# Start-up phase rework: SP placed under the manual schedule, input loads split and reordered, and first-batch key work moved into the prologue

A Trainium2 kernel in Tile, reviewed for correctness before it was run.

## The reference

~~~python
import numpy as np
import jax
import jax.numpy as jnp
def _softmax(x, axis=-1):
    return jax.nn.softmax(x, axis=axis)
def _gelu(x):
    return jax.nn.gelu(x, approximate=True)
def _silu(x):
    return jax.nn.silu(x)
def _sigmoid(x):
    return jax.nn.sigmoid(x)
def _layernorm(x, axis=-1, eps=1e-05):
    m = jnp.mean(x, axis=axis, keepdims=True)
    v = jnp.var(x, axis=axis, keepdims=True)
    return (x - m) / jnp.sqrt(v + eps)
def _scatter_add(tgt, idx, src, axis=0):
    return tgt.at[idx].add(src)
def _segment_sum(src, seg, n):
    return jax.ops.segment_sum(src, seg, n)
kernel_name = 'mk_flamingo_gated_d1_seqx_r4_56dd21'
def setup_inputs(seed: int=0):
    np.random.seed(seed)
    _w = jnp.asarray
    def _rec_inputs():
        import jax
        import jax.numpy as jnp
        _rk = jax.random.key(seed)
        x = -0.0003929 + 0.9999 * jax.random.normal(jax.random.fold_in(_rk, 1), (4, 512, 256), jnp.float32)
        _lenS = 512 - jax.random.randint(jax.random.fold_in(_rk, 7), (4,), 0, max(1, 512 // 4) + 1, jnp.int32)
        _lenS2 = 1601 - jax.random.randint(jax.random.fold_in(_rk, 8), (4,), 0, max(1, 1601 // 4) + 1, jnp.int32)
        _ctx_768P = jax.random.normal(jax.random.fold_in(_rk, 11), (4, 16, 192), jnp.float32)
        _ctx_768c = jax.random.dirichlet(jax.random.fold_in(_rk, 511), 0.3 * jnp.ones((16,), jnp.float32), (4, 1601))
        _ctx_768t = jnp.einsum('bsk,bkd->bsd', _ctx_768c, _ctx_768P)
        _ctx_768t = _ctx_768t * jax.lax.rsqrt(jnp.mean(jnp.square(_ctx_768t)) + 1e-12) * 0.953939
        ctx_768 = -0.00055796 + 0.999787 * (_ctx_768t + 0.3 * jax.random.normal(jax.random.fold_in(_rk, 611), (4, 1601, 192), jnp.float32))
        _g = jax.random.normal(jax.random.fold_in(_rk, 9001), (2, 1), jnp.float32)
        _g = jnp.sign(_g) * jnp.maximum(jnp.abs(_g), 1.0) + (_g == 0) * 1.0
        g_xattn = _g[0]
        g_ffn = _g[1]
        return (x, ctx_768, g_xattn, g_ffn)
    x, ctx_768, g_xattn, g_ffn = _rec_inputs()
    def _L0_xattn_setup():
        import jax, jax.numpy as jnp
        import numpy as np
        IMAGE_DIM = 256
        TEXT_DIM = 192
        NUM_HEADS = 16
        HEAD_DIM = IMAGE_DIM // NUM_HEADS
        key = jax.random.key(seed)
        ks = jax.random.split(key, 14)
        B, N, M = (4, 1024, 128)
        s_img = 1.0 / np.sqrt(IMAGE_DIM)
        s_txt = 1.0 / np.sqrt(TEXT_DIM)
        s_ff = 1.0 / np.sqrt(2 * IMAGE_DIM)
        return {'x': jax.random.normal(ks[0], (B, N, IMAGE_DIM), jnp.float32), 'y': jax.random.normal(ks[1], (B, M, TEXT_DIM), jnp.float32), 'Wq': jax.random.normal(ks[2], (IMAGE_DIM, IMAGE_DIM), jnp.float32) * s_img, 'bq': jax.random.normal(ks[3], (IMAGE_DIM,), jnp.float32) * s_img, 'Wk': jax.random.normal(ks[4], (TEXT_DIM, IMAGE_DIM), jnp.float32) * s_txt, 'bk': jax.random.normal(ks[5], (IMAGE_DIM,), jnp.float32) * s_txt, 'Wv': jax.random.normal(ks[6], (TEXT_DIM, IMAGE_DIM), jnp.float32) * s_txt, 'bv': jax.random.normal(ks[7], (IMAGE_DIM,), jnp.float32) * s_txt, 'W1': jax.random.normal(ks[8], (IMAGE_DIM, 2 * IMAGE_DIM), jnp.float32) * s_img, 'b1': jax.random.normal(ks[9], (2 * IMAGE_DIM,), jnp.float32) * s_img, 'W2': jax.random.normal(ks[10], (2 * IMAGE_DIM, IMAGE_DIM), jnp.float32) * s_ff, 'b2': jax.random.normal(ks[11], (IMAGE_DIM,), jnp.float32) * s_ff}
    _L0_xattn_all = _L0_xattn_setup()
    _L0_xattn_in = {k: v for k, v in _L0_xattn_all.items() if k in ('Wq', 'bq', 'Wk', 'bk', 'Wv', 'bv', 'W1', 'b1', 'W2', 'b2')}
    del _L0_xattn_all
    def _L0_ffn_setup():
        import jax, jax.numpy as jnp
        import numpy as np
        B, S, H, I, E_ROUTED, TOP_K = (8, 512, 256, 512, 8, 2)
        def _expert(x, Wg, Wu, Wd):
            return jax.nn.silu(x @ Wg.T) * (x @ Wu.T) @ Wd.T
        key = jax.random.key(seed)
        ks = jax.random.split(key, 9)
        s = 0.02
        return {'x': jax.random.normal(ks[0], (B, S, H), dtype=jnp.float32), 'Wg_s': jax.random.normal(ks[1], (I, H), dtype=jnp.float32) * s, 'Wu_s': jax.random.normal(ks[2], (I, H), dtype=jnp.float32) * s, 'Wd_s': jax.random.normal(ks[3], (H, I), dtype=jnp.float32) * s, 'Wg': jax.random.normal(ks[4], (E_ROUTED, I, H), dtype=jnp.float32) * s, 'Wu': jax.random.normal(ks[5], (E_ROUTED, I, H), dtype=jnp.float32) * s, 'Wd': jax.random.normal(ks[6], (E_ROUTED, H, I), dtype=jnp.float32) * s, 'Wr': jax.random.normal(ks[7], (E_ROUTED, H), dtype=jnp.float32) * s, 'rb': jnp.zeros((E_ROUTED,), dtype=jnp.float32)}
    _L0_ffn_all = _L0_ffn_setup()
    _L0_ffn_in = {k: v for k, v in _L0_ffn_all.items() if k in ('Wg_s', 'Wu_s', 'Wd_s', 'Wg', 'Wu', 'Wd', 'Wr', 'rb')}
    del _L0_ffn_all
    return {'x': x, 'ctx_768': ctx_768, 'g_xattn': g_xattn, 'g_ffn': g_ffn, 'L0_xattn_Wq': _L0_xattn_in['Wq'], 'L0_xattn_bq': _L0_xattn_in['bq'], 'L0_xattn_Wk': _L0_xattn_in['Wk'], 'L0_xattn_bk': _L0_xattn_in['bk'], 'L0_xattn_Wv': _L0_xattn_in['Wv'], 'L0_xattn_bv': _L0_xattn_in['bv'], 'L0_xattn_W1': _L0_xattn_in['W1'], 'L0_xattn_b1': _L0_xattn_in['b1'], 'L0_xattn_W2': _L0_xattn_in['W2'], 'L0_xattn_b2': _L0_xattn_in['b2'], 'L0_ffn_Wg_s': _L0_ffn_in['Wg_s'], 'L0_ffn_Wu_s': _L0_ffn_in['Wu_s'], 'L0_ffn_Wd_s': _L0_ffn_in['Wd_s'], 'L0_ffn_Wg': _L0_ffn_in['Wg'], 'L0_ffn_Wu': _L0_ffn_in['Wu'], 'L0_ffn_Wd': _L0_ffn_in['Wd'], 'L0_ffn_Wr': _L0_ffn_in['Wr'], 'L0_ffn_rb': _L0_ffn_in['rb']}
def reference(x, ctx_768, g_xattn, g_ffn, L0_xattn_Wq, L0_xattn_bq, L0_xattn_Wk, L0_xattn_bk, L0_xattn_Wv, L0_xattn_bv, L0_xattn_W1, L0_xattn_b1, L0_xattn_W2, L0_xattn_b2, L0_ffn_Wg_s, L0_ffn_Wu_s, L0_ffn_Wd_s, L0_ffn_Wg, L0_ffn_Wu, L0_ffn_Wd, L0_ffn_Wr, L0_ffn_rb):
    import jax
    import jax.numpy as jnp
    def _L0_xattn_ref(x, y, Wq, bq, Wk, bk, Wv, bv, W1, b1, W2, b2):
        import jax, jax.numpy as jnp
        import numpy as np
        IMAGE_DIM = 256
        TEXT_DIM = 192
        NUM_HEADS = 16
        HEAD_DIM = IMAGE_DIM // NUM_HEADS
        B, N, _ = x.shape
        M = y.shape[1]
        q = (x @ Wq + bq).reshape(B, N, NUM_HEADS, HEAD_DIM)
        k = (y @ Wk + bk).reshape(B, M, NUM_HEADS, HEAD_DIM)
        v = (y @ Wv + bv).reshape(B, M, NUM_HEADS, HEAD_DIM)
        scale = 1.0 / np.sqrt(HEAD_DIM)
        scores = jnp.einsum('bnhd,bmhd->bhnm', q, k) * scale
        attn = jax.nn.softmax(scores, axis=-1)
        out = jnp.einsum('bhnm,bmhd->bnhd', attn, v).reshape(B, N, IMAGE_DIM)
        h = jax.nn.relu(out @ W1 + b1)
        return h @ W2 + b2
    def _L0_ffn_ref(x, Wg_s, Wu_s, Wd_s, Wg, Wu, Wd, Wr, rb):
        import jax, jax.numpy as jnp
        import numpy as np
        B, S, H, I, E_ROUTED, TOP_K = (8, 512, 256, 512, 8, 2)
        def _expert(x, Wg, Wu, Wd):
            return jax.nn.silu(x @ Wg.T) * (x @ Wu.T) @ Wd.T
        shared = _expert(x, Wg_s, Wu_s, Wd_s)
        logits = jnp.einsum('bsh,eh->bse', x, Wr) + rb
        probs = jax.nn.sigmoid(logits)
        scores, idx = jax.lax.top_k(probs, TOP_K)
        cw = (jax.nn.one_hot(idx, E_ROUTED, dtype=x.dtype) * scores[..., None]).sum(-2)
        out = shared
        for e in range(E_ROUTED):
            out = out + cw[..., e:e + 1] * _expert(x, Wg[e], Wu[e], Wd[e])
        return out
    x = x + jnp.tanh(g_xattn[0]) * _L0_xattn_ref(_layernorm(x, axis=-1), ctx_768, L0_xattn_Wq, L0_xattn_bq, L0_xattn_Wk, L0_xattn_bk, L0_xattn_Wv, L0_xattn_bv, L0_xattn_W1, L0_xattn_b1, L0_xattn_W2, L0_xattn_b2)
    x = x + jnp.tanh(g_ffn[0]) * _L0_ffn_ref(_layernorm(x, axis=-1), L0_ffn_Wg_s, L0_ffn_Wu_s, L0_ffn_Wd_s, L0_ffn_Wg, L0_ffn_Wu, L0_ffn_Wd, L0_ffn_Wr, L0_ffn_rb)
    return x
_drawn_inputs = setup_inputs
def setup_inputs(seed=0):
    import zlib
    import numpy as np
    out = dict(_drawn_inputs(seed))
    spreads = {'L0_ffn_rb': (0.0, 0.8)}
    factors = {'L0_xattn_bq': 8.0,
     'L0_xattn_bk': 64.0,
     'L0_ffn_Wg': 3.174,
     'L0_ffn_Wu': 3.135,
     'L0_ffn_Wd': 3.135,
     'L0_ffn_Wr': 3.669,
     'L0_ffn_Wg_s': 3.177,
     'L0_ffn_Wu_s': 2.908,
     'L0_ffn_Wd_s': 2.914}
    for name, (base, spread) in spreads.items():
        noise = np.random.default_rng([zlib.crc32(name.encode()), seed]).standard_normal(out[name].shape)
        drawn = base * np.exp(spread * noise) if base else spread * noise
        out[name] = jnp.asarray(drawn.astype(out[name].dtype))
    for name, factor in factors.items():
        out[name] = (out[name] * factor).astype(out[name].dtype)
    return out
~~~

## The kernel before

This version passed the check below.

~~~python
from contextlib import ExitStack
import concourse.bass as bass
import concourse.tile as tile
from concourse import mybir
from concourse.masks import make_identity, make_upper_triangular
from concourse._compat import with_exitstack
FP = mybir.dt.float32
AF = mybir.ActivationFunctionType
ALU = mybir.AluOpType
AX = mybir.AxisListType
PSUM = bass.MemoryType.PSUM
P = 128
EPS = 1e-5
HD = 16
HS = 32
HPG = P // HS
TOP = 2
I32 = mybir.dt.int32
U32 = mybir.dt.uint32
@with_exitstack
def kernel_body(
    ctx: ExitStack,
    tc: tile.TileContext,
    x: bass.AP,
    ctxT: bass.AP,
    gates: bass.AP,
    wq: bass.AP,
    bq: bass.AP,
    wk: bass.AP,
    bk: bass.AP,
    wv: bass.AP,
    bv: bass.AP,
    w1: bass.AP,
    b1: bass.AP,
    w2: bass.AP,
    b2: bass.AP,
    wgT: bass.AP,
    wuT: bass.AP,
    wdT: bass.AP,
    wrT: bass.AP,
    rb: bass.AP,
    sel: bass.AP,
    order: bass.AP,
    out: bass.AP,
):
    nc = tc.nc
    B, D, M = ctxT.shape
    NT, H = x.shape
    S = NT // B
    NTB = S // P
    G = wq.shape[1] // P
    NG = B * G
    NH = G * HPG
    KC = D // 2
    NKT = -(-M // P)
    NCH = 4
    CH = -(-M // NCH)
    chunks = [(c * CH, min(CH, M - c * CH)) for c in range(NCH)]
    NW = M // S
    assert S == NTB * P and NW * S < M and M - NW * S <= P and NTB * NW + 1 == NKT
    ktiles = [(t * P, min(P, M - t * P)) for t in range(NKT)]
    NE = wgT.shape[0]
    NR = NE - 1
    I = wgT.shape[2]
    NI = I // P
    NF = w1.shape[1] // P
    SCALE = 1.0 / HD**0.5
    const = ctx.enter_context(tc.tile_pool(name="const", bufs=1))
    resid = ctx.enter_context(tc.tile_pool(name="resid", bufs=1))
    ident = const.tile([P, P], FP, name="ident")
    make_identity(nc, ident)
    eps_t = const.tile([P, 1], FP, name="eps_t")
    nc.vector.memset(eps_t, EPS)
    xs = []
    for b in range(B):
        xb = resid.tile([P, NTB, H], FP, name=f"xb{b}")
        xs.append(xb)
    def load_x(b):
        nc.sync.dma_start(
            out=xs[b], in_=x[b * S : (b + 1) * S, :].rearrange("(t p) h -> p t h", p=P)
        )
    load_x(0)
    x2T = resid.tile([P, 2, NT], FP, name="x2T")
    xn2 = resid.tile([P, NT // P, H], FP, name="xn2")
    TILES = (TOP * NT + NR * (P - 1)) // P
    slots_x = tc.dram_tile([TILES * P, H], FP, name="slots_x")
    slots_y = tc.dram_tile([TILES * P, H], FP, name="slots_y")
    lgt = resid.tile([P, NT // P, NR], FP, name="lgt")
    def load_expert(e, w):
        nc.sync.dma_start(
            out=w[:, 0:2, :], in_=wgT[e].rearrange("(c p) i -> p c i", p=P)
        )
        nc.sync.dma_start(
            out=w[:, 2:4, :], in_=wuT[e].rearrange("(c p) i -> p c i", p=P)
        )
        nc.sync.dma_start(
            out=w[:, 4:6, :].rearrange("p c (k h) -> p (c k) h", h=H),
            in_=wdT[e].rearrange("(c p) h -> p c h", p=P),
        )
    gt = const.tile([P, 2], FP, name="gt")
    bq_t = const.tile([P, G], FP, name="bq_t")
    b1_t = const.tile([P, NF], FP, name="b1_t")
    rb_t = const.tile([P, NR], FP, name="rb_t")
    ord_t = const.tile([P, NR], FP, name="ord_t")
    wr_t = const.tile([P, 2, NR], FP, name="wr_t")
    xattn = ExitStack()
    wts = xattn.enter_context(tc.tile_pool(name="wts", bufs=1))
    wq_t = wts.tile([P, 2, G * P], FP, name="wq_t")
    wk_t = wts.tile([KC + 1, 2, NH * HD], FP, name="wk_t")
    wv_t = wts.tile([KC + 1, 2, G * P], FP, name="wv_t")
    w1_t = wts.tile([P, 2, NF * P], FP, name="w1_t")
    w2_t = wts.tile([P, NF, H], FP, name="w2_t")
    b2_t = wts.tile([P, H], FP, name="b2_t")
    p2 = xattn.enter_context(tc.tile_pool(name="p2", bufs=2))
    p1 = xattn.enter_context(tc.tile_pool(name="p1", bufs=1))
    esp = xattn.enter_context(tc.tile_pool(name="esp", bufs=10))
    ps_sc = xattn.enter_context(tc.tile_pool(name="ps_sc", bufs=3, space=PSUM))
    ps_mx = xattn.enter_context(tc.tile_pool(name="ps_mx", bufs=3, space=PSUM))
    ps_av = xattn.enter_context(tc.tile_pool(name="ps_av", bufs=1, space=PSUM))
    ps_ms = xattn.enter_context(tc.tile_pool(name="ps_ms", bufs=1, space=PSUM))
    ctx_t = p1.tile([KC + 1, 2, M], FP, name="ctx_t")
    nc.vector.memset(ctx_t[KC : KC + 1, :, :], 1.0)
    ks = [p1.tile([P, M], FP, name=f"ks_{n}") for n in range(3)]
    vs = [p1.tile([P, NH, HS], FP, name=f"vs_{n}") for n in range(NKT + 2)]
    neg = p1.tile([P, NTB, HPG, HS], FP, name="neg")
    for t in ks:
        nc.gpsimd.memset(t, 1.0)
    for t in vs:
        nc.gpsimd.memset(t, 0.0)
        nc.gpsimd.memset(t[:, :, HD : HD + 1], 1.0)
    nc.gpsimd.memset(neg, 0.0)
    def load_ctx(b):
        nc.sync.dma_start(
            out=ctx_t[:KC], in_=ctxT[b].rearrange("(c p) m -> p c m", p=KC)
        )
    wk_slots = p1.tile([P, NF, S], FP, tag="hid", name="wk_slots")[: KC + 1, :2, :]
    nc.sync.dma_start(out=wk_slots[:KC], in_=wk.rearrange("(c p) n -> p c n", p=KC))
    nc.sync.dma_start(
        out=wk_slots[KC : KC + 1, 1, :].rearrange("o (g p) -> o g p", p=P),
        in_=bk.rearrange("(o p) g -> o g p", o=1),
    )
    load_ctx(0)
    nc.sync.dma_start(out=wq_t, in_=wq.rearrange("(c p) n -> p c n", p=P))
    nc.sync.dma_start(out=bq_t, in_=bq)
    nc.sync.dma_start(out=wv_t[:KC], in_=wv.rearrange("(c p) n -> p c n", p=KC))
    nc.sync.dma_start(
        out=wv_t[KC : KC + 1, 1, :], in_=bv.rearrange("(o n) -> o n", o=1)
    )
    load_x(1)
    nc.sync.dma_start(out=gt, in_=gates.partition_broadcast(P))
    for h in range(NH):
        nc.sync.dma_start(
            out=w1_t[h * HD % P : h * HD % P + HD, h * HD // P, :],
            in_=w1[h * HS : h * HS + HD, :],
        )
    nc.sync.dma_start(out=b1_t, in_=b1)
    nc.sync.dma_start(out=w2_t, in_=w2.rearrange("(c p) n -> p c n", p=P))
    nc.sync.dma_start(out=b2_t, in_=b2.partition_broadcast(P))
    for b in range(2, B):
        load_x(b)
    nc.sync.dma_start(out=rb_t, in_=rb.partition_broadcast(P))
    nc.sync.dma_start(out=ord_t, in_=order.partition_broadcast(P))
    nc.sync.dma_start(out=wr_t, in_=wrT.rearrange("(c p) e -> p c e", p=P))
    zero = const.tile([P, H], FP, name="zero")
    nc.vector.memset(zero, 0.0)
    for i in range(TILES):
        nc.sync.dma_start(out=slots_x[i * P : (i + 1) * P, :], in_=zero)
    tg = const.tile([P, 2], FP, name="tg")
    def ln_stats(mv, t, src):
        st = p2.tile([P, 6], FP, tag="bnst")
        nc.vector.bn_stats(st, src)
        nc.vector.bn_aggr(mv[:, t, :], st)
    def ln_rstd(rstd, mv):
        n = mv.shape[1]
        std = p2.tile([P, NT // P], FP, tag="std")
        nc.scalar.activation(std[:, :n], mv[:, :, 1], AF.Sqrt, bias=eps_t)
        nc.vector.reciprocal(rstd, std[:, :n])
    def ln_apply(dst, src, mv, rstd, t):
        nc.gpsimd.tensor_scalar(
            dst, src, mv[:, t, 0:1], rstd[:, t : t + 1], ALU.subtract, ALU.mult
        )
    mv1 = const.tile([P, NT // P, 2], FP, name="mv1")
    rstd1 = const.tile([P, NT // P], FP, name="rstd1")
    mv2 = const.tile([P, NT // P, 2], FP, name="mv2")
    rstd2 = const.tile([P, NT // P], FP, name="rstd2")
    xnT, qT, qA, mxs = {}, {}, {}, {}
    kd, hid, oT, toks = {}, {}, {}, {}
    def side():
        return ps_ms.tile([P, S], FP, tag="ms", name="ms")
    def rows(b):
        return slice(b * NTB, (b + 1) * NTB)
    def stats1(b, t):
        ln_stats(mv1, b * NTB + t, xs[b][:, t, :])
    def rstd_of(b, mv, rstd):
        ln_rstd(rstd[:, rows(b)], mv[:, rows(b), :])
    def apply(b, mv, rstd):
        for t in range(NTB):
            tt = b * NTB + t
            ln_apply(xn2[:, tt, :], xs[b][:, t, :], mv, rstd, tt)
    def turned(b, c, dst, ps):
        ps = side() if ps is None else ps
        for t in range(NTB):
            nc.tensor.transpose(
                ps[:, t * P : (t + 1) * P],
                xn2[:, b * NTB + t, c * P : (c + 1) * P],
                ident,
            )
        nc.scalar.copy(dst, ps)
    def make_xnT(b, c, ps=None):
        if c == 0:
            xnT[b] = p1.tile([P, 2, S], FP, tag="xnT", name=f"xnT_{b}")
        turned(b, c, xnT[b][:, c, :], ps)
    def make_q(i, ps=None):
        b, g = divmod(i, G)
        ps = side() if ps is None else ps
        for c in range(2):
            nc.tensor.matmul(
                ps,
                lhsT=wq_t[:, c, g * P : (g + 1) * P],
                rhs=xnT[b][:, c, :],
                start=(c == 0),
                stop=(c == 1),
            )
        qT[i] = p2.tile([P, S], FP, tag="qT", name=f"qT_{i}")
        nc.scalar.activation(qT[i], ps, AF.Identity, bias=bq_t[:, g : g + 1])
        mxs[i] = p2.tile([P, NTB, HPG, NCH], FP, tag="mxs", name=f"mxs_{i}")
    def make_k(b, h2, part, ps=None):
        if part == 0:
            kd[b, h2] = p1.tile([P, M], FP, tag="kd", name=f"kd_{b}_{h2}")
        o, n = chunks[part]
        ps = side() if ps is None else ps
        for c in range(2):
            r = slice(0, KC + c)
            nc.tensor.matmul(
                ps[:, :n],
                lhsT=wk_t[r, c, h2 * P : (h2 + 1) * P],
                rhs=ctx_t[r, c, o : o + n],
                start=(c == 0),
                stop=(c == 1),
            )
        nc.scalar.copy(kd[b, h2][:, o : o + n], ps[:, :n])
    def spread(i):
        b, g = divmod(i, G)
        for j in range(HPG):
            r = (g % 2 * HPG + j) * HD
            nc.sync.dma_start(
                out=ks[i % 3][j * HS : j * HS + HD, :], in_=kd[b, g // 2][r : r + HD, :]
            )
    def v_of(b, kt):
        return vs[(b * NKT + kt) % (NKT + 2)]
    def make_v(b, kt):
        o, n = ktiles[kt]
        ps = side()
        heads = wv_t.rearrange("p c (h d) -> p c h d", d=HS)
        for c in range(2):
            r = slice(0, KC + c)
            nc.tensor.matmul(
                ps[:n, : NH * HD],
                lhsT=ctx_t[r, c, o : o + n],
                rhs=heads[r, c, :, :HD],
                start=(c == 0),
                stop=(c == 1),
            )
        nc.scalar.copy(
            v_of(b, kt)[:n, :, :HD],
            ps[:n, : NH * HD].rearrange("p (h d) -> p h d", d=HD),
        )
    def slot_of(j):
        return slice(j * HS, (j + 1) * HS)
    def maximum(i, u, j, ps):
        if u < NTB * NW:
            qb, c = divmod(u, NW)
            nc.tensor.matmul(
                ps,
                lhsT=qT[i][slot_of(j), qb * P : (qb + 1) * P],
                rhs=ks[i % 3][slot_of(j), c * S : (c + 1) * S],
                start=True,
                stop=True,
            )
        else:
            for qb in range(NTB):
                nc.tensor.matmul(
                    ps[:, qb * P : (qb + 1) * P],
                    lhsT=qT[i][slot_of(j), qb * P : (qb + 1) * P],
                    rhs=ks[i % 3][slot_of(j), M - P : M],
                    start=True,
                    stop=True,
                )
    def reduce_max(i, u, j, ps):
        if u < NTB * NW:
            qb, c = divmod(u, NW)
            nc.vector.tensor_reduce(mxs[i][:, qb, j, c : c + 1], ps, AX.X, ALU.max)
        else:
            nc.vector.tensor_reduce(
                mxs[i][:, :, j, NW : NW + 1].rearrange("p t o -> p (t o)"),
                ps.rearrange("p (t k) -> p t k", k=P),
                AX.X,
                ALU.max,
            )
    def negate(i):
        nc.vector.tensor_reduce(
            neg[:, :, :, HD : HD + 1].rearrange("p t j o -> p (t j o)"),
            mxs[i].rearrange("p t j c -> p (t j) c"),
            AX.X,
            ALU.max,
            negate=True,
        )
    negT = {}
    def turn_neg(i):
        negT[i] = side()
        for t in range(NTB):
            nc.tensor.transpose(
                negT[i][:, t * P : (t + 1) * P],
                neg[:, t].rearrange("p j d -> p (j d)"),
                ident,
            )
    def qA_add(i):
        qA[i] = p2.tile([P, S], FP, tag="qA", name=f"qA_{i}")
        nc.vector.tensor_tensor(qA[i], qT[i], negT[i], ALU.add)
    def score(i, kt, j, ps):
        o, n = ktiles[kt]
        r = slot_of(j)
        nc.tensor.matmul(
            ps[:n, :], lhsT=ks[i % 3][r, o : o + n], rhs=qA[i][r, :], start=True, stop=True
        )
    es, avs = {}, {}
    def exponent(i, kt, j, ps):
        n = ktiles[kt][1]
        es[(i * NKT + kt) % 2, j] = esp.tile([P, S], FP, tag="es", name="es")
        nc.scalar.activation(es[(i * NKT + kt) % 2, j][:n], ps[:n], AF.Exp, scale=SCALE)
    av = {}
    def add_values(i, kt):
        b, g = divmod(i, G)
        if kt == 0:
            av[i] = ps_av.tile([P, S], FP, tag="av", name=f"av_{i}")
        n = ktiles[kt][1]
        for j in range(HPG):
            nc.tensor.matmul(
                av[i][j * HS : (j + 1) * HS, :],
                lhsT=v_of(b, kt)[:n, g * HPG + j, :],
                rhs=es[(i * NKT + kt) % 2, j][:n, :],
                start=(kt == 0),
                stop=(kt == NKT - 1),
            )
        if kt == NKT - 1:
            avs[i] = p2.tile([P, S], FP, tag="avs", name=f"avs_{i}")
            nc.vector.tensor_copy(avs[i], av[i])
    def normalize(i):
        b, g = divmod(i, G)
        if g == 0:
            toks[b] = p1.tile([P, NTB, NH * HD], FP, tag="toks", name=f"toks_{b}")
        ps = side()
        for t in range(NTB):
            nc.tensor.transpose(
                ps[:, t * P : (t + 1) * P], avs[i][:, t * P : (t + 1) * P], ident
            )
        heads = ps.rearrange("p (t j d) -> p t j d", j=HPG, d=HS)
        rec = p2.tile([P, NTB, HPG, 1], FP, tag="rec")
        nc.vector.reciprocal(
            rec.rearrange("p t j o -> p t (j o)"),
            heads[:, :, :, HD : HD + 1].rearrange("p t j o -> p t (j o)"),
        )
        nc.vector.tensor_tensor(
            toks[b].rearrange("p t (h d) -> p t h d", d=HD)[:, :, g * HPG : (g + 1) * HPG, :],
            heads[:, :, :, :HD],
            rec.to_broadcast([P, NTB, HPG, HD]),
            ALU.mult,
        )
    def make_oT(b, h2):
        if h2 == 0:
            oT[b] = p1.tile([P, 2, S], FP, tag="oT", name=f"oT_{b}")
        ps = side()
        for t in range(NTB):
            nc.tensor.transpose(
                ps[:, t * P : (t + 1) * P], toks[b][:, t, h2 * P : (h2 + 1) * P], ident
            )
        nc.scalar.copy(oT[b][:, h2, :], ps)
    def mlp_in(b, f):
        if f == 0:
            hid[b] = p1.tile([P, NF, S], FP, tag="hid", name=f"hid_{b}")
        ps = side()
        for c in range(2):
            nc.tensor.matmul(
                ps,
                lhsT=w1_t[:, c, f * P : (f + 1) * P],
                rhs=oT[b][:, c, :],
                start=(c == 0),
                stop=(c == 1),
            )
        nc.scalar.activation(hid[b][:, f, :], ps, AF.Relu, bias=b1_t[:, f : f + 1])
    def mlp_out(b, t):
        ps = side()
        for f in range(NF):
            nc.tensor.matmul(
                ps[:, :H],
                lhsT=hid[b][:, f, t * P : (t + 1) * P],
                rhs=w2_t[:, f, :],
                start=(f == 0),
                stop=(f == NF - 1),
            )
        y = p2.tile([P, H], FP, tag="y")
        nc.vector.tensor_tensor(y, ps[:, :H], b2_t, ALU.add)
        xt = xs[b][:, t, :]
        nc.vector.scalar_tensor_tensor(xt, y, tg[:, 0:1], xt, ALU.mult, ALU.add)
        ln_stats(mv2, b * NTB + t, xt)
    def route(b, part):
        if part < 2:
            turned(b, part, x2T[:, part, b * S : (b + 1) * S], None)
            return
        ps = side().rearrange("p (t e) -> p t e", t=NTB)[:, :, :NR]
        for t in range(NTB):
            tt = b * NTB + t
            for c in range(2):
                nc.tensor.matmul(
                    ps[:, t, :],
                    lhsT=x2T[:, c, tt * P : (tt + 1) * P],
                    rhs=wr_t[:, c, :],
                    start=(c == 0),
                    stop=(c == 1),
                )
        nc.vector.tensor_tensor(
            lgt[:, rows(b), :],
            ps,
            rb_t.unsqueeze(1).to_broadcast([P, NTB, NR]),
            ALU.add,
        )
    LAST = NG * NKT - 1
    early = [[] for _ in range(LAST + 1)]
    late = [[] for _ in range(LAST + 1)]
    def put(where, i, kt, work, *args):
        where[i * NKT + kt].append(lambda: work(*args))
    for i in range(NG):
        b, g = divmod(i, G)
        nb = b + 1 if b + 1 < B else None
        if i:
            put(early, i, 1, normalize, i - 1)
        if g == 0:
            for part in range(NCH):
                put(late, i, part, make_k, b, 1, part)
            put(late, i, 3, spread, i + 2)
            put(late, i, 4, make_q, i + 2)
            if b:
                put(late, i, 5, make_oT, b - 1, 0)
                put(late, i, 6, make_oT, b - 1, 1)
                for f in range(NF):
                    put(late, i, 7 + f, mlp_in, b - 1, f)
                put(late, i, 11, mlp_out, b - 1, 0)
                put(late, i, 12, mlp_out, b - 1, 1)
        if g == 1:
            put(late, i, 0, spread, i + 2)
            put(late, i, 3, make_q, i + 2)
            if b:
                put(late, i, 1, mlp_out, b - 1, 2)
                put(late, i, 2, mlp_out, b - 1, 3)
                put(late, i, 7, rstd_of, b - 1, mv2, rstd2)
                put(late, i, 7, apply, b - 1, mv2, rstd2)
                for part in range(3):
                    put(late, i, 10 + part, route, b - 1, part)
            if nb:
                put(late, i, 0, load_ctx, nb)
                for t in range(NTB):
                    put(late, i, 3 + t, stats1, nb, t)
                put(late, i, 7, rstd_of, nb, mv1, rstd1)
                put(late, i, 7, apply, nb, mv1, rstd1)
        if g == 2 and nb:
            put(late, i, 0, make_xnT, nb, 0)
            put(late, i, 2, make_xnT, nb, 1)
            for part in range(NCH):
                put(late, i, 3 + part, make_k, nb, 0, part)
            put(late, i, 6, spread, i + 2)
            put(late, i, 7, make_q, i + 2)
            put(late, i, 9, make_v, nb, 0)
            put(late, i, 10, make_v, nb, 1)
        if g == 3 and nb:
            put(late, i, 0, spread, i + 2)
            put(early, i, 4, make_q, i + 2)
            for kt in range(NKT - 2):
                put(late, i, kt, make_v, nb, kt + 2)
    def step(s):
        scores = divmod(s + 1, NKT) if 0 <= s + 1 <= LAST else None
        mi, u = divmod(s + 2, NKT)
        maxima = (mi + 1, u) if mi + 1 < NG else None
        turning = u == 0 and mi < NG
        if turning:
            negate(mi)
        for half in range(2):
            burst = []
            for n in range(2):
                if scores and not maxima and not half:
                    burst.append((score, exponent, scores, 2 * n, ps_sc, "sc"))
                    burst.append((score, exponent, scores, 2 * n + 1, ps_mx, "mx"))
                if scores and maxima:
                    burst.append((score, exponent, scores, 2 * half + n, ps_sc, "sc"))
                if maxima:
                    burst.append((maximum, reduce_max, maxima, 2 - 2 * half + n, ps_mx, "mx"))
            made = []
            for first, then, at, j, pool, tag in burst:
                made.append(pool.tile([P, S], FP, tag=tag, name=tag))
                first(*at, j, made[-1])
            if half and turning:
                qA_add(mi)
            for (first, then, at, j, pool, tag), ps in zip(burst, made):
                then(*at, j, ps)
            if not half:
                if s >= 0:
                    add_values(*divmod(s, NKT))
                    for work in early[s]:
                        work()
                if turning:
                    turn_neg(mi)
        if s >= 0:
            for work in late[s]:
                work()
    with tc.manual_schedule(
        engines={
            mybir.EngineType.PE,
            mybir.EngineType.Activation,
            mybir.EngineType.DVE,
        }
    ):
        for c in range(2):
            r = slice(0, KC + c)
            nc.vector.tensor_copy(
                wk_t[r, c, :].rearrange("p (h d) -> p h d", d=HD),
                wk_slots[r, c, :].rearrange("p (h d) -> p h d", d=HS)[:, :, :HD],
            )
        for t in range(NTB):
            stats1(0, t)
        rstd_of(0, mv1, rstd1)
        for t in range(NTB):
            nc.vector.tensor_scalar(
                xn2[:, t, :],
                xs[0][:, t, :],
                mv1[:, t, 0:1],
                rstd1[:, t : t + 1],
                ALU.subtract,
                ALU.mult,
            )
        for part in range(NCH):
            make_k(0, 0, part, ps_sc.tile([P, S], FP, tag="sc", name="k0"))
        spread(0)
        spread(1)
        for c in range(2):
            make_xnT(0, c, ps_mx.tile([P, S], FP, tag="mx", name="xnT0"))
        make_q(0, ps_mx.tile([P, S], FP, tag="mx", name="q0"))
        make_q(1)
        nc.scalar.activation(tg, gt, AF.Tanh)
        for u in range(NKT):
            made = []
            for j in range(HPG):
                pool, tag = (ps_mx, "mx") if j % 2 else (ps_sc, "sc")
                made.append(pool.tile([P, S], FP, tag=tag, name=tag))
                maximum(0, u, j, made[-1])
            for j in range(HPG):
                reduce_max(0, u, j, made[j])
            make_v(0, u)
        for s in range(-2, LAST + 1):
            step(s)
        normalize(NG - 1)
        for h2 in range(2):
            make_oT(B - 1, h2)
        for f in range(NF):
            mlp_in(B - 1, f)
        for t in range(NTB):
            mlp_out(B - 1, t)
        rstd_of(B - 1, mv2, rstd2)
        apply(B - 1, mv2, rstd2)
        for part in range(3):
            route(B - 1, part)
    xattn.close()
    moe = ctx.enter_context(tc.tile_pool(name="moe", bufs=1))
    work = ctx.enter_context(tc.tile_pool(name="work", bufs=2))
    ps_g = ctx.enter_context(tc.tile_pool(name="ps_g", bufs=2, space=PSUM))
    ps_u = ctx.enter_context(tc.tile_pool(name="ps_u", bufs=2, space=PSUM))
    ps_t = ctx.enter_context(tc.tile_pool(name="ps_t", bufs=1, space=PSUM))
    ps_x = ctx.enter_context(tc.tile_pool(name="ps_x", bufs=1, space=PSUM))
    ps_o = ctx.enter_context(tc.tile_pool(name="ps_o", bufs=2, space=PSUM))
    w_sh = moe.tile([P, 6, I], FP, name="w_sh")
    load_expert(0, w_sh)
    w_all = moe.tile([P, NR, 6, I], FP, name="w_all")
    for e in range(NR):
        load_expert(e + 1, w_all[:, e])
    NTT = NT // P
    shp = [P, NTT, NR]
    triu = moe.tile([P, P], FP, name="triu")
    make_upper_triangular(nc, triu, 1.0, diag=False)
    ones = moe.tile([P, P], FP, name="ones")
    nc.vector.memset(ones, 1.0)
    steps_i = moe.tile([P, TILES], I32, name="steps_i")
    nc.gpsimd.iota(steps_i, pattern=[[1, TILES]], base=0, channel_multiplier=0)
    steps = moe.tile([P, TILES], FP, name="steps")
    nc.vector.tensor_copy(steps, steps_i)
    def shared_up(b):
        hT = [
            work.tile([P, S], FP, tag="hT", name=f"hT_{b}_{f}", bufs=6) for f in range(NI)
        ]
        cols = slice(b * S, (b + 1) * S)
        for f in range(NI):
            gp = ps_g.tile([P, S], FP, tag="g")
            up = ps_u.tile([P, S], FP, tag="u")
            for off, ps in ((0, gp), (2, up)):
                for c in range(2):
                    nc.tensor.matmul(
                        ps,
                        lhsT=w_sh[:, off + c, f * P : (f + 1) * P],
                        rhs=x2T[:, c, cols],
                        start=(c == 0),
                        stop=(c == 1),
                    )
            sg = work.tile([P, S], FP, tag="sg")
            nc.scalar.activation(sg, gp, AF.Silu)
            nc.vector.tensor_tensor(hT[f], sg, up, ALU.mult)
        return hT
    wd_sh = w_sh[:, 4:6, :].rearrange("p c (k h) -> p (c k) h", h=H)
    def shared_down(b, hT):
        for t in range(NTB):
            op = ps_o.tile([P, H], FP, tag="o")
            for f in range(NI):
                nc.tensor.matmul(
                    op,
                    lhsT=hT[f][:, t * P : (t + 1) * P],
                    rhs=wd_sh[:, f, :],
                    start=(f == 0),
                    stop=(f == NI - 1),
                )
            xt = xs[b][:, t, :]
            nc.vector.scalar_tensor_tensor(xt, op, tg[:, 1:2], xt, ALU.mult, ALU.add)
    prob = moe.tile(shp, FP, name="prob")
    picks = [moe.tile(shp, FP, name=f"pick{k}") for k in range(TOP)]
    cws = [moe.tile([P, NTT], FP, name=f"cw{k}") for k in range(TOP)]
    slot = moe.tile([P, NTT, TOP], U32, name="slot")
    tile_e = moe.tile([1, TILES], I32, name="tile_e")
    def routing():
        ordb = ord_t.unsqueeze(1).to_broadcast(shp)
        nc.scalar.activation(prob, lgt, AF.Sigmoid)
        left = moe.tile(shp, FP, name="left")
        hits = moe.tile(shp, FP, name="hits")
        top = moe.tile([P, NTT, 1], FP, name="top")
        top2 = top.rearrange("p t o -> p (t o)")
        def first_best(dst, src):
            nc.vector.tensor_reduce(top2, src, AX.X, ALU.max)
            nc.vector.tensor_tensor(hits, src, top.to_broadcast(shp), ALU.is_equal)
            nc.vector.tensor_tensor(hits, hits, ordb, ALU.mult)
            nc.vector.tensor_reduce(top2, hits, AX.X, ALU.max)
            nc.vector.tensor_tensor(dst, ordb, top.to_broadcast(shp), ALU.is_equal)
        first_best(picks[0], prob)
        nc.vector.scalar_tensor_tensor(left, picks[0], -2.0, prob, ALU.mult, ALU.add)
        first_best(picks[1], left)
        both = moe.tile(shp, FP, name="both")
        nc.vector.tensor_tensor(both, picks[0], picks[1], ALU.add)
        flat = both.rearrange("p t e -> p (t e)")
        before = ps_x.tile([P, NTT * NR], FP, tag="x", name="before")
        nc.tensor.matmul(before, lhsT=triu, rhs=flat, start=True, stop=True)
        total = ps_t.tile([P, NTT * NR], FP, tag="t", name="total")
        nc.tensor.matmul(total, lhsT=ones, rhs=flat, start=True, stop=True)
        tot = moe.tile(shp, FP, name="tot")
        nc.vector.tensor_copy(tot.rearrange("p t e -> p (t e)"), total)
        acc = [moe.tile(shp, FP, name=f"acc{k}") for k in range(2)]
        src, d, k = tot, 1, 0
        while d < NTT:
            dst = acc[k]
            nc.vector.tensor_copy(dst[:, :d, :], src[:, :d, :])
            nc.vector.tensor_tensor(
                dst[:, d:, :], src[:, d:, :], src[:, : NTT - d, :], ALU.add
            )
            src, d, k = dst, 2 * d, 1 - k
        count = src[:, NTT - 1, :]
        wide = [P, NR, NTT]
        full = moe.tile(wide, FP, name="full")
        marks = moe.tile([P, NTT], FP, name="marks")
        nc.vector.tensor_scalar(marks, steps[:, :NTT], float(P), None, ALU.mult)
        nc.vector.tensor_tensor(
            full,
            count.unsqueeze(2).to_broadcast(wide),
            marks.unsqueeze(1).to_broadcast(wide),
            ALU.is_gt,
        )
        used = moe.tile([P, NR], FP, name="used")
        nc.vector.tensor_reduce(used, full, AX.X, ALU.add)
        ends = [moe.tile([P, NR], FP, name=f"ends{k}") for k in range(2)]
        end, d, k = used, 1, 0
        while d < NR:
            dst = ends[k]
            nc.vector.tensor_copy(dst[:, :d], end[:, :d])
            nc.vector.tensor_tensor(dst[:, d:], end[:, d:], end[:, : NR - d], ALU.add)
            end, d, k = dst, 2 * d, 1 - k
        owner = [1, TILES, NR]
        past = moe.tile(owner, FP, name="past")
        nc.vector.tensor_tensor(
            past,
            end[0:1].unsqueeze(1).to_broadcast(owner),
            steps[0:1].unsqueeze(2).to_broadcast(owner),
            ALU.is_le,
        )
        te = moe.tile([1, TILES], FP, name="te")
        nc.vector.tensor_reduce(te, past, AX.X, ALU.add)
        nc.vector.tensor_scalar(tile_e, te, float(NR - 1), None, ALU.min)
        base = moe.tile([P, NR], FP, name="base")
        nc.vector.tensor_tensor(base, end, used, ALU.subtract)
        nc.vector.tensor_scalar(base, base, float(P), None, ALU.mult)
        row = moe.tile(shp, FP, name="row")
        nc.vector.tensor_tensor(row, src, tot, ALU.subtract)
        nc.vector.tensor_tensor(
            row, row, before.rearrange("p (t e) -> p t e", e=NR), ALU.add
        )
        nc.vector.tensor_tensor(
            row, row, base.unsqueeze(1).to_broadcast(shp), ALU.add
        )
        got = moe.tile([P, NTT], FP, name="got")
        for k in range(TOP):
            nc.vector.tensor_tensor(hits, picks[k], row, ALU.mult)
            nc.vector.tensor_reduce(got, hits, AX.X, ALU.add)
            nc.vector.tensor_copy(slot[:, :, k], got)
        for k in range(TOP):
            nc.vector.tensor_tensor(hits, picks[k], prob, ALU.mult)
            nc.vector.tensor_reduce(cws[k], hits, AX.X, ALU.add)
            nc.vector.tensor_scalar(cws[k], cws[k], tg[:, 1:2], None, ALU.mult)
    def scatter():
        for t in range(NTT):
            for k in range(TOP):
                ins = nc.gpsimd.indirect_dma_start(
                    out=slots_x,
                    out_offset=bass.IndirectOffsetOnAxis(ap=slot[:, t, k : k + 1], axis=0),
                    in_=xn2[:, t, :],
                    in_offset=None,
                    bounds_check=TILES * P - 1,
                )
                tc.declare_no_dep(
                    ins.ins,
                    group="scatter",
                    reason="the rows of different pairs differ",
                )
                tc.add_to_no_dep_group("scatter", ins.ins)
    w_flat = w_all.rearrange("p e c i -> p (e c i)")
    owners = {}
    xT = {}
    hid2 = {}
    hT2 = {}
    def take(i):
        xg = work.tile([P, H], FP, tag="xg", bufs=4)
        nc.sync.dma_start(out=xg, in_=slots_x[i * P : (i + 1) * P, :])
        ps = ps_x.tile([P, 2, P], FP, tag="x")
        for c in range(2):
            nc.tensor.transpose(ps[:, c, :], xg[:, c * P : (c + 1) * P], ident)
        xT[i] = work.tile([P, 2, P], FP, tag="xT", name=f"xT_{i}")
        nc.scalar.copy(xT[i], ps)
    def half(i, ps, off):
        for c in range(2):
            nc.tensor.matmul(
                ps,
                lhsT=xT[i][:, c, :],
                rhs=w_flat[:, bass.ds(owners[i] + (off + c) * I, I)],
                start=(c == 0),
                stop=(c == 1),
            )
    def turn(i):
        ps = ps_t.tile([P, NI, P], FP, tag="t")
        for f in range(NI):
            nc.tensor.transpose(ps[:, f, :], hid2[i][:, f * P : (f + 1) * P], ident)
        hT2[i] = work.tile([P, NI, P], FP, tag="hT2", name=f"hT2_{i}")
        nc.scalar.copy(hT2[i], ps)
    def give(i):
        ps = ps_o.tile([P, H], FP, tag="o")
        for f in range(NI):
            nc.tensor.matmul(
                ps,
                lhsT=hT2[i][:, f, :],
                rhs=w_flat[:, bass.ds(owners[i] + 4 * I + f * H, H)],
                start=(f == 0),
                stop=(f == NI - 1),
            )
        y = work.tile([P, H], FP, tag="y", bufs=3)
        nc.vector.tensor_copy(y, ps)
        nc.sync.dma_start(out=slots_y[i * P : (i + 1) * P, :], in_=y)
    def own(i):
        e = nc.tensor.value_load(tile_e[0:1, i : i + 1], min_val=0, max_val=NR - 1)
        owners[i] = nc.tensor.snap(e * (6 * I))
    with tc.manual_schedule(engines={mybir.EngineType.PE}):
        hT = shared_up(0)
        routing()
        scatter()
        shared_down(0, hT)
        hT = shared_up(1)
        shared_down(1, hT)
        take(0)
        for i in range(TILES):
            own(i)
            gp = ps_g.tile([P, I], FP, tag="g")
            half(i, gp, 0)
            if i:
                turn(i - 1)
            up = ps_u.tile([P, I], FP, tag="u")
            half(i, up, 2)
            sg = work.tile([P, I], FP, tag="sg")
            nc.scalar.activation(sg, gp, AF.Silu)
            hid2[i] = work.tile([P, I], FP, tag="hid2", name=f"hid2_{i}")
            nc.vector.tensor_tensor(hid2[i], sg, up, ALU.mult)
            if i + 1 < TILES:
                take(i + 1)
            if i:
                give(i - 1)
        hT = shared_up(2)
        turn(TILES - 1)
        give(TILES - 1)
        shared_down(2, hT)
        hT = shared_up(3)
        shared_down(3, hT)
    for b in range(B):
        for t in range(NTB):
            tt = b * NTB + t
            xt = xs[b][:, t, :]
            for k in range(TOP):
                yk = work.tile([P, H], FP, tag="yk", bufs=6)
                nc.gpsimd.indirect_dma_start(
                    out=yk,
                    out_offset=None,
                    in_=slots_y,
                    in_offset=bass.IndirectOffsetOnAxis(ap=slot[:, tt, k : k + 1], axis=0),
                    bounds_check=TILES * P - 1,
                )
                nc.vector.scalar_tensor_tensor(
                    xt, yk, cws[k][:, tt : tt + 1], xt, ALU.mult, ALU.add
                )
        nc.sync.dma_start(
            out=out[b * S : (b + 1) * S, :].rearrange("(t p) h -> p t h", p=P),
            in_=xs[b],
        )
def _laid_out(inputs):
    import numpy as np
    f = np.float32
    a = {k: np.asarray(v) for k, v in inputs.items()}
    nh = a["L0_xattn_Wq"].shape[1] // HD
    n = nh * HS
    def slots(w, fill=0.0):
        w = w.reshape(-1, nh, HD)
        s = np.zeros((w.shape[0], nh, HS), f)
        s[:, :, :HD] = w
        s[:, :, HD] = fill
        return s.reshape(-1, n)
    def columns(v):
        return v.reshape(-1, P).T
    sel = np.zeros((P, P), f)
    for r in range(0, P, HS):
        sel[r + HD, r : r + HS] = 1.0
    w1 = a["L0_xattn_W1"]
    w1s = np.zeros((nh, HS, w1.shape[1]), f)
    w1s[:, :HD] = w1.reshape(nh, HD, -1)
    nr = a["L0_ffn_Wr"].shape[0]
    def experts(shared, routed):
        return np.concatenate([a[shared][None], a[routed]]).transpose(0, 2, 1)
    return {
        "x": a["x"].reshape(-1, a["x"].shape[-1]),
        "ctxT": a["ctx_768"].transpose(0, 2, 1),
        "gates": np.concatenate([a["g_xattn"], a["g_ffn"]]),
        "wq": slots(a["L0_xattn_Wq"]),
        "bq": columns(slots(a["L0_xattn_bq"])),
        "wk": slots(a["L0_xattn_Wk"]),
        "bk": columns(slots(a["L0_xattn_bk"], 1.0)),
        "wv": slots(a["L0_xattn_Wv"]),
        "bv": slots(a["L0_xattn_bv"], 1.0).reshape(-1),
        "w1": w1s.reshape(n, -1),
        "b1": columns(a["L0_xattn_b1"]),
        "w2": a["L0_xattn_W2"],
        "b2": a["L0_xattn_b2"],
        "wgT": experts("L0_ffn_Wg_s", "L0_ffn_Wg"),
        "wuT": experts("L0_ffn_Wu_s", "L0_ffn_Wu"),
        "wdT": experts("L0_ffn_Wd_s", "L0_ffn_Wd"),
        "wrT": a["L0_ffn_Wr"].T,
        "rb": a["L0_ffn_rb"],
        "sel": sel,
        "order": np.arange(nr, 0, -1).astype(f),
    }
def kernel(**inputs):
    import numpy as np
    import concourse.bacc as bacc
    from concourse.bass_utils import run_bass_kernel_spmd
    nc = bacc.Bacc("TRN2", target_bir_lowering=False, num_devices=1)
    arrays, args = {}, []
    for name, v in _laid_out(inputs).items():
        v = np.ascontiguousarray(v)
        arrays[f"in_{name}"] = v
        args.append(
            nc.dram_tensor(f"in_{name}", v.shape, mybir.dt.from_np(v.dtype), kind="ExternalInput").ap()
        )
    shape = np.asarray(inputs["x"]).shape
    flat = (shape[0] * shape[1], shape[2])
    args.append(nc.dram_tensor("out", flat, FP, kind="ExternalOutput").ap())
    with tile.TileContext(nc) as tc:
        kernel_body(tc, *args)
    r = run_bass_kernel_spmd(nc, [arrays], core_ids=[0])
    return r.results[0]["out"].reshape(shape)
~~~

## The change

The change shortens the time before the first score matmuls by fixing the order of the SP DMAs and issuing first only what the first keys and queries need: the key weights, batch 0 of `x`, the context in four column pieces, and the query weights. The remaining weights and batches are loaded after the first two `spread` calls, and the clearing of `slots_x` moves into the second head group's steps. Batch 0's second half of the keys (`make_k(0, 1, ...)`) is made between the prologue's maximum passes, with the value tiles running two trips behind, so that `spread(2)` can start before the main steps. The key-weight compaction moves from the Vector engine to the Scalar engine, and early key chunks are interleaved with the layernorm.

~~~diff
--- before.py
+++ after.py
@@ -78,9 +78,8 @@
     def load_x(b):
         nc.sync.dma_start(
             out=xs[b], in_=x[b * S : (b + 1) * S, :].rearrange("(t p) h -> p t h", p=P)
         )
-    load_x(0)
     x2T = resid.tile([P, 2, NT], FP, name="x2T")
     xn2 = resid.tile([P, NT // P, H], FP, name="xn2")
     TILES = (TOP * NT + NR * (P - 1)) // P
     slots_x = tc.dram_tile([TILES * P, H], FP, name="slots_x")
@@ -124,47 +123,53 @@
     vs = [p1.tile([P, NH, HS], FP, name=f"vs_{n}") for n in range(NKT + 2)]
     neg = p1.tile([P, NTB, HPG, HS], FP, name="neg")
     for t in ks:
         nc.gpsimd.memset(t, 1.0)
+    nc.gpsimd.memset(neg, 0.0)
     for t in vs:
         nc.gpsimd.memset(t, 0.0)
         nc.gpsimd.memset(t[:, :, HD : HD + 1], 1.0)
-    nc.gpsimd.memset(neg, 0.0)
-    def load_ctx(b):
+    def load_ctx(b, parts=1):
+        n = M // parts
+        for p in range(parts):
+            o, e = p * n, (p + 1) * n if p + 1 < parts else M
+            nc.sync.dma_start(
+                out=ctx_t[:KC, :, o:e],
+                in_=ctxT[b].rearrange("(c p) m -> p c m", p=KC)[:, :, o:e],
+            )
+    wk_slots = p1.tile([P, NF, S], FP, tag="hid", name="wk_slots")[: KC + 1, :2, :]
+    def first_loads():
         nc.sync.dma_start(
-            out=ctx_t[:KC], in_=ctxT[b].rearrange("(c p) m -> p c m", p=KC)
-        )
-    wk_slots = p1.tile([P, NF, S], FP, tag="hid", name="wk_slots")[: KC + 1, :2, :]
-    nc.sync.dma_start(out=wk_slots[:KC], in_=wk.rearrange("(c p) n -> p c n", p=KC))
-    nc.sync.dma_start(
-        out=wk_slots[KC : KC + 1, 1, :].rearrange("o (g p) -> o g p", p=P),
-        in_=bk.rearrange("(o p) g -> o g p", o=1),
-    )
-    load_ctx(0)
-    nc.sync.dma_start(out=wq_t, in_=wq.rearrange("(c p) n -> p c n", p=P))
-    nc.sync.dma_start(out=bq_t, in_=bq)
-    nc.sync.dma_start(out=wv_t[:KC], in_=wv.rearrange("(c p) n -> p c n", p=KC))
-    nc.sync.dma_start(
-        out=wv_t[KC : KC + 1, 1, :], in_=bv.rearrange("(o n) -> o n", o=1)
-    )
-    load_x(1)
-    nc.sync.dma_start(out=gt, in_=gates.partition_broadcast(P))
-    for h in range(NH):
+            out=wk_slots[KC : KC + 1, 1, :].rearrange("o (g p) -> o g p", p=P),
+            in_=bk.rearrange("(o p) g -> o g p", o=1),
+        )
+        nc.sync.dma_start(out=wk_slots[:KC], in_=wk.rearrange("(c p) n -> p c n", p=KC))
+        load_x(0)
+        load_ctx(0, NCH)
+        nc.sync.dma_start(out=wq_t, in_=wq.rearrange("(c p) n -> p c n", p=P))
+        nc.sync.dma_start(out=bq_t, in_=bq)
+    def other_loads():
         nc.sync.dma_start(
-            out=w1_t[h * HD % P : h * HD % P + HD, h * HD // P, :],
-            in_=w1[h * HS : h * HS + HD, :],
-        )
-    nc.sync.dma_start(out=b1_t, in_=b1)
-    nc.sync.dma_start(out=w2_t, in_=w2.rearrange("(c p) n -> p c n", p=P))
-    nc.sync.dma_start(out=b2_t, in_=b2.partition_broadcast(P))
-    for b in range(2, B):
-        load_x(b)
-    nc.sync.dma_start(out=rb_t, in_=rb.partition_broadcast(P))
-    nc.sync.dma_start(out=ord_t, in_=order.partition_broadcast(P))
-    nc.sync.dma_start(out=wr_t, in_=wrT.rearrange("(c p) e -> p c e", p=P))
+            out=wv_t[KC : KC + 1, 1, :], in_=bv.rearrange("(o n) -> o n", o=1)
+        )
+        nc.sync.dma_start(out=wv_t[:KC], in_=wv.rearrange("(c p) n -> p c n", p=KC))
+        nc.sync.dma_start(out=gt, in_=gates.partition_broadcast(P))
+        for b in range(1, B):
+            load_x(b)
+        for h in range(NH):
+            nc.sync.dma_start(
+                out=w1_t[h * HD % P : h * HD % P + HD, h * HD // P, :],
+                in_=w1[h * HS : h * HS + HD, :],
+            )
+        nc.sync.dma_start(out=b1_t, in_=b1)
+        nc.sync.dma_start(out=w2_t, in_=w2.rearrange("(c p) n -> p c n", p=P))
+        nc.sync.dma_start(out=b2_t, in_=b2.partition_broadcast(P))
+        nc.sync.dma_start(out=rb_t, in_=rb.partition_broadcast(P))
+        nc.sync.dma_start(out=ord_t, in_=order.partition_broadcast(P))
+        nc.sync.dma_start(out=wr_t, in_=wrT.rearrange("(c p) e -> p c e", p=P))
     zero = const.tile([P, H], FP, name="zero")
     nc.vector.memset(zero, 0.0)
-    for i in range(TILES):
+    def clear_slots(i):
         nc.sync.dma_start(out=slots_x[i * P : (i + 1) * P, :], in_=zero)
     tg = const.tile([P, 2], FP, name="tg")
     def ln_stats(mv, t, src):
         st = p2.tile([P, 6], FP, tag="bnst")
@@ -434,11 +439,12 @@
         nb = b + 1 if b + 1 < B else None
         if i:
             put(early, i, 1, normalize, i - 1)
         if g == 0:
-            for part in range(NCH):
-                put(late, i, part, make_k, b, 1, part)
-            put(late, i, 3, spread, i + 2)
+            if b:
+                for part in range(NCH):
+                    put(late, i, part, make_k, b, 1, part)
+                put(late, i, 3, spread, i + 2)
             put(late, i, 4, make_q, i + 2)
             if b:
                 put(late, i, 5, make_oT, b - 1, 0)
                 put(late, i, 6, make_oT, b - 1, 1)
@@ -475,8 +481,10 @@
             put(late, i, 0, spread, i + 2)
             put(early, i, 4, make_q, i + 2)
             for kt in range(NKT - 2):
                 put(late, i, kt, make_v, nb, kt + 2)
+    for i in range(TILES):
+        put(late, 1, i % NKT, clear_slots, i)
     def step(s):
         scores = divmod(s + 1, NKT) if 0 <= s + 1 <= LAST else None
         mi, u = divmod(s + 2, NKT)
         maxima = (mi + 1, u) if mi + 1 < NG else None
@@ -515,18 +523,22 @@
         engines={
             mybir.EngineType.PE,
             mybir.EngineType.Activation,
             mybir.EngineType.DVE,
+            mybir.EngineType.SP,
         }
     ):
+        first_loads()
         for c in range(2):
             r = slice(0, KC + c)
-            nc.vector.tensor_copy(
+            nc.scalar.copy(
                 wk_t[r, c, :].rearrange("p (h d) -> p h d", d=HD),
                 wk_slots[r, c, :].rearrange("p (h d) -> p h d", d=HS)[:, :, :HD],
             )
         for t in range(NTB):
             stats1(0, t)
+        for part in range(2):
+            make_k(0, 0, part, ps_sc.tile([P, S], FP, tag="sc", name="k0"))
         rstd_of(0, mv1, rstd1)
         for t in range(NTB):
             nc.vector.tensor_scalar(
                 xn2[:, t, :],
@@ -535,26 +547,33 @@
                 rstd1[:, t : t + 1],
                 ALU.subtract,
                 ALU.mult,
             )
-        for part in range(NCH):
-            make_k(0, 0, part, ps_sc.tile([P, S], FP, tag="sc", name="k0"))
-        spread(0)
-        spread(1)
+        make_k(0, 0, 2, ps_sc.tile([P, S], FP, tag="sc", name="k0"))
         for c in range(2):
             make_xnT(0, c, ps_mx.tile([P, S], FP, tag="mx", name="xnT0"))
+        make_k(0, 0, 3, ps_sc.tile([P, S], FP, tag="sc", name="k0"))
+        spread(0)
         make_q(0, ps_mx.tile([P, S], FP, tag="mx", name="q0"))
+        spread(1)
+        other_loads()
         make_q(1)
-        nc.scalar.activation(tg, gt, AF.Tanh)
         for u in range(NKT):
             made = []
             for j in range(HPG):
                 pool, tag = (ps_mx, "mx") if j % 2 else (ps_sc, "sc")
                 made.append(pool.tile([P, S], FP, tag=tag, name=tag))
                 maximum(0, u, j, made[-1])
             for j in range(HPG):
                 reduce_max(0, u, j, made[j])
-            make_v(0, u)
+            if u > 1:
+                make_v(0, u - 2)
+            if u > 1 and u % 3 == 1:
+                make_k(0, 1, u // 3 - 1)
+        nc.scalar.activation(tg, gt, AF.Tanh)
+        spread(2)
+        for kt in range(NKT - 2, NKT):
+            make_v(0, kt)
         for s in range(-2, LAST + 1):
             step(s)
         normalize(NG - 1)
         for h2 in range(2):
~~~

## The check

The check is the build for the chip, then a run in the instruction-level simulator with its race detector on. The run must end, and the outputs must be finite and agree with the reference within bounds. The ways it can end:

A. it passes
B. a data race: two accesses to the same memory (SBUF, PSUM or DRAM) that nothing orders, a PSUM bank conflict among them
C. a semaphore race: a wait that different increments can meet, or an increment or clear that is not ordered with a wait and can change what the wait sees
D. deadlock or hang: instructions wait on each other for ever, whether the build finds the cycle, the simulator stops, or the run times out
E. NaN or inf turns up in an output or on the way
F. wrong values: finite, but they differ from the reference by more than the check allows
G. a read of memory that was never written or still holds another tile's data, or an access out of bounds
H. the build refuses the kernel: no space, an operand or instruction that the hardware rules do not allow, or a check of the builder such as low-precision accumulation
I. the chip stops the program with an error

## The review, before the run

Sizes: M = 1601, NKT = 13, NCH = 4, CH = 401, NTB = 4, NW = 3, G = 4, NG = 16, TILES = 5112 // 128 = 39. The key chunks are (0,401), (401,401), (802,401) and (1203,398).

**Second half of batch 0's keys (`kd[0, 1]`), least trusted.** The step list used to make these keys with `put(late, i, part, make_k, b, 1, part)` for all four parts. That line now sits under `if b:`, so for b = 0 only the prologue makes them:

`if u > 1 and u % 3 == 1: make_k(0, 1, u // 3 - 1)`

Here `u` runs over `range(13)`, that is 0 to 12.
- The values with `u % 3 == 1` are 1, 4, 7 and 10, and `u > 1` drops 1.
- u = 4 makes part 0, u = 7 makes part 1, and u = 10 makes part 2.
- Part 3 would need u = 13, which the loop never reaches.
- The lines after the loop are the Tanh, `spread(2)` and two `make_v` calls. No `make_k(0, 1, 3)` exists elsewhere.

`kd_0_1` therefore has columns 0 to 1202 written and columns 1203 to 1600 never written. `spread(2)` then reads `kd[b, g // 2][r : r + HD, :]`, all 1601 columns, on rows 0 to 63. `spread(3)` does the same on rows 64 to 127.

The tag `kd` lives in `p1` with one slot. `kd_0_1` takes it over from `kd_0_0`, whose four parts were all written, including columns 1203 to 1600. Those bytes still belong to the earlier tile, so they are stale rather than NaN. The simulator refuses such a read at the first DMA of `spread(2)`. Without that check, heads 8 to 15 of batch 0 would use heads 0 to 7's keys for the last 398 positions, giving finite wrong values.

No race precedes it. The stale writes and the new parts are all ACT copies in program order, and `spread(2)` waits for the new parts.

**SP order and deadlock.** SP now runs in program order.
- `spread(0)` and `spread(1)` wait for `make_k(0,0,*)`, whose loaded inputs come from `first_loads()`, and for the `nc.gpsimd.memset` of their `ks` tiles.
- `other_loads()` follows and brings `wv_t` before the first `make_v`, at u = 2, and `gt` before the Tanh.
- `kd_0_1`'s first write, at u = 4, waits for `spread(0)` and `spread(1)`, both already ahead on SP.
- `load_ctx(1)` at step 13 overwrites `ctx_t` after all batch 0 readers.
- In later batches, each `spread(i + 2)` waits for PE reads of the ks buffer that end before its step.

No cycle found.

**PSUM.** Pools take 3 + 3 + 1 + 1 = 8 banks, as before. The four `k0` tiles rotate over three `sc` slots. The fourth waits for the first ACT copy, which precedes it in ACT order. `side()` has one slot, and each use is drained by ACT or the Vector engine before the next.

**Context pieces.** n = 400 gives (0,400), (400,800), (800,1200) and (1200,1601), so all columns are covered. Key chunk 0 spans two pieces, and the dependency tracking covers both. With `parts=1` the call is the old one.

**Key weights.** `wk_slots` gets rows 0 to 95 for both chunks and row 96 for chunk 1. The two `nc.scalar.copy` calls read exactly those, in fp32. The `hid` slot passes on much later.

**Values.** The loop makes tiles 0 to 10 and the tail makes 11 and 12. All 13 precede step 0's `add_values`.

**`slots_x` clears.** All 39 are queued, three per step, at steps 13 to 25, well before `scatter()`. The DRAM tile's write order is still tracked.

**Other.** `tg` is set before its first use in `mlp_out`. The `neg` memset only moves earlier. Numerics are otherwise unchanged.

Chances: A 2%, B 1%, C 1%, D 3%, E 3%, F 6%, G 82%, H 1%, I 1%.

Forecast: G.

## The result

The version read memory that it had not written, or went out of bounds.

~~~text
RuntimeError: Attempt to read data for sbuf tensor kd_0_1_360 (id: 65) accessed memory that's potentially conflicting with
  - kd_0_0_204 (line 234, id: 58)
~~~

## The repair

A later version passed the same check. Against the failing version:

~~~diff
--- before.py
+++ after.py
@@ -567,8 +567,8 @@
                 reduce_max(0, u, j, made[j])
             if u > 1:
                 make_v(0, u - 2)
-            if u > 1 and u % 3 == 1:
-                make_k(0, 1, u // 3 - 1)
+            if u % 2 and 0 <= u // 2 - 1 < NCH:
+                make_k(0, 1, u // 2 - 1)
         nc.scalar.activation(tg, gt, AF.Tanh)
         spread(2)
         for kt in range(NKT - 2, NKT):
~~~

## Why

The prologue never makes the last quarter of batch 0's second key tile, yet `spread(2)` copies all 1601 columns of rows 0 to 63.

Before the change, `kd[0, 1]` was filled from the step list: `put(late, i, part, make_k, b, 1, part)` ran for all four parts, followed by `spread`. The change puts those lines under `if b:`, so batch 0 depends on the prologue alone:

`if u > 1 and u % 3 == 1:`
`make_k(0, 1, u // 3 - 1)`

`u` runs from 0 to 12. The values with `u % 3 == 1` are 1, 4, 7 and 10, and `u > 1` drops 1. The three left give parts 0, 1 and 2; part 3 would need u = 13. No other line calls `make_k(0, 1, 3)`.

With `CH` = 401 and `M` = 1601, part 3 is `chunks[3]` = (1203, 398). Columns 1203 to 1600 of `kd_0_1` are therefore never written.

`kd` is a tag of the pool `p1`, which has `bufs=1`, and both tiles are `[P, M]`. `kd_0_1` takes the slot of `kd_0_0` at its first write, in part 0. `kd_0_0` had all four parts written, so the unwritten columns still hold its data.

After the loop, `spread(2)` reads `kd[b, g // 2][r : r + HD, :]`, which is every column. That matches the message: a read for `kd_0_1_360` touched memory held by `kd_0_0_204`. The message does not name the reading instruction. `spread` is the only code that reads `kd`, and `spread(2)` is the first call to read this tile.

The repair changes two lines: `if u % 2 and 0 <= u // 2 - 1 < NCH:` and `make_k(0, 1, u // 2 - 1)`. The odd trips 3, 5, 7 and 9 now make parts 0, 1, 2 and 3. Trip 1 gives −1 and trip 11 gives 4, and both are excluded.

All 1601 columns are written before `spread(2)`. This is a cure: the keys that the scores need are now computed, and no check is bypassed. `spread(0)` and `spread(1)`, which read the slot's earlier tile, are issued before the loop in both versions.

The rest of the change stayed in the version that passed. That covers SP under the manual schedule, `first_loads` and `other_loads`, the context pieces, the copies on the Scalar engine, the delayed `make_v`, and `clear_slots`. None of it has to do with the fault.

The evidence does not settle whether, or by how much, the outputs would have missed the bounds had the read been allowed. That was not run.

## On a chip

Yes, by the code: on a chip `spread(2)` and `spread(3)` would copy the old bytes, so heads 8 to 15 of batch 0 would score context positions 1203 to 1600 against the keys of heads 0 to 7. The result would be finite and wrong, with no error expected, since nothing shown says the chip tracks which tile owns a byte. No run on a chip is shown.

## The review in hindsight

The review was right in both letter and cause. The deciding step was to list the trips that pass the condition instead of trusting its shape: "The values with `u % 3 == 1` are 1, 4, 7 and 10, and `u > 1` drops 1." Setting the three remaining trips against `NCH` = 4 showed part 3 missing, and the search for another `make_k(0, 1, 3)` closed the case.

The second useful step separated stale memory from unwritten memory. It noted that `p1` gives tag `kd` one slot and that `kd_0_0` had been written in full. That predicted a refused read over an earlier tile's bytes, not NaN, and the message names exactly that pair of tiles.

The review placed the read at the first DMA of `spread(2)`. The tool text is consistent with that but does not name the instruction.

## What to carry to other kernels

When work moves from a plain `for part in range(n)` to a condition on another loop's counter, write out the trips that pass and check that every part appears exactly once before the first reader. Test both ends of the range, where a guard or a short trip count drops a part.

Where the tile shares a single slot with an earlier one of its tag, the missing part holds whatever the earlier tile wrote there. A simulator that tracks tile ownership refuses the read, while here, by the code, the values themselves would be finite and plausible.
